# A change to a kernel

A Trainium2 kernel in raw Bass. Each change is traced through the code before it is run; then its result is given, and at the end why.

## The inputs

The reference program's inputs, by name, type and shape:

~~~text
L0_attn_x: float32 [1, 2048, 128]
L0_attn_Wq: float32 [128, 128]
L0_attn_bq: float32 [128]
L0_attn_Wk: float32 [128, 128]
L0_attn_bk: float32 [128]
L0_attn_Wv: float32 [128, 128]
L0_attn_bv: float32 [128]
L0_attn_Wo: float32 [128, 128]
L0_attn_bo: float32 [128]
L0_ffn_router_w: float32 [16, 128]
L0_ffn_gate_up_proj: float32 [16, 128, 256]
L0_ffn_down_proj: float32 [16, 128, 128]
L0_ffn_shared_gate_w: float32 [512, 128]
L0_ffn_shared_up_w: float32 [512, 128]
L0_ffn_shared_down_w: float32 [128, 512]
L0_c: float32 [1, 128]
L0_wmod: float32 [128, 768]
L1_attn_Wk: float32 [128, 16]
L1_attn_Wv: float32 [128, 16]
L1_attn_Wq: float32 [8, 128, 16]
L1_attn_Wp: float32 [128, 128]
L1_attn_bp: float32 [128]
L1_ffn_W_r: float32 [128, 128]
L1_ffn_W_k: float32 [128, 128]
L1_ffn_W_v: float32 [128, 128]
L1_ffn_mu_r: float32 [128]
L1_ffn_mu_k: float32 [128]
L1_c: float32 [1, 128]
L1_wmod: float32 [128, 768]
~~~

## The kernel

This version passes the check below. Parts that the changes do not touch are left out, as marked.

~~~python
import concourse.bass as bass
from concourse import mybir
from contextlib import ExitStack
F32 = mybir.dt.float32
BF16 = mybir.dt.bfloat16
U32 = mybir.dt.uint32
I32 = mybir.dt.int32
ALU = mybir.AluOpType
ACT = mybir.ActivationFunctionType
AX = mybir.AxisListType
S = 2048
CH = 512
EPS = 1e-5
NEG = -1e30
LEAD = {(L, u): 5 if L == 0 or u == 7 else 4 if u > 4 else 3 for L, n in ((0, 16), (1, 8)) for u in range(n)}
MOST = (3, 5)
LAG = 1
STORED = (16 * 7, 16 * 5)
LOADED = {"k": 96, "q": 192, "k1": 48, "q1": 96}
PARTS = {("k", c): 2 for c in range(4)} | {("q", 0): 2}
PICKED = (("k", 0), ("q", 0))
PART_OF = {"k": (0, 1, 2, 0, 1, 0), "q": (0, 0, 0, 1, 1, 2)}
GROUPS = ((0, 12, 0, 28), (12, 16, 28, 20))
NT = 48
SLOTS = (16, 8)
UNITS = ([(c, q) for c in range(4) for q in range(4)], [(c, q) for c in range(4) for q in range(2)])
DCOLS = (8, 16)
QUADS = (4, 2)
STEPS0 = 256
PO = {n: i + 1 for i, n in enumerate(("ones", "k1", "mh", "id0", "id", "h0", "va", "idb", "mq0", "mq",
                                      "it0", "it1", "ub0", "xp0", "ub"))}
SCALED = {n: i + 1 for i, n in enumerate(("wo", "bo", "bp", "wp", "wvv", "dn"))}
def kts(L, u):
    return 16 if L == 0 else 4 * (UNITS[1][u][0] + 1)
def first_col(L, u, kt):
    return 0 if L == 0 else max(0, 128 * (kt - 4 * UNITS[1][u][0]))
def score_tiles(L, u):
    if L == 0:
        pairs = [(qt, kb) for kb in range(4) for qt in range(4)] if u == 0 else [(qt, kb) for qt in range(4) for kb in range(4)]
        return [(qt, pair, kb) for qt, kb in pairs for pair in range(2)]
    return [(qt, pair, kb) for qt in range(4) for kb in range(UNITS[1][u][0] + 1) for pair in range(2)]
class Plan:
    def __init__(self):
        self.order, self.turn, self.used, self.over, self.full, self.fills = [], {}, {}, {}, {}, {}
        self.slot, self.split_eng, self.xh_prev, self.pv = {}, {}, {}, {}
        self.wide, self.masks = set(), {}
        self.xb = self.pvs = self.s_next = self.t_next = self.tails = 0
        self.xh_key = [None, None]
        self.n_eng = {"dv": 0, "po": 0}
        self.gate = {}
    def stage(self, *a):
        self.order.append(a)
    def take(self, key, bank, over=(), filled=True):
        n = self.used.get(bank, 0)
        self.used[bank] = n + 1
        if filled:
            self.full[key] = self.fills[bank] = self.fills.get(bank, 0) + 1
        self.turn[key] = (bank, n)
        if over:
            self.over[key] = [(b, self.used.get(b, 0)) for b in over]
    def next_t(self):
        self.t_next += 1
        return f"T{(self.t_next - 1) % 3}"
    def norm(self, st, c):
        if st in (0, 3):
            self.xh_prev[st, c] = self.xh_key[c % 2]
        self.stage("norm", st, c)
    def turn_h(self, st, c, bank, over=()):
        self.take(("turn", st, c), bank, over)
        if st in (0, 3):
            self.xh_key[c % 2] = ("turn", st, c)
        self.stage("turn", st, c)
    def project(self, kind, c, bank, half=None):
        self.slot[kind, c] = len(self.slot)
        self.take((kind, c), bank)
        self.stage("project", kind, c, half)
    def split(self, kind, c, eng):
        self.n_eng[eng] += 1
        self.split_eng[kind, c] = (eng, self.n_eng[eng])
        self.stage("split", kind, c)
def make_plan():
    P = Plan()
    loads = []
    def load_slabs():
        while loads:
            kind, c = loads.pop(0)
            if (kind, c) not in PICKED:
                P.stage("load", kind, c, 0)
    def load_rest(*chunks):
        for kind, c in chunks:
            P.stage("load", kind, c, 1)
    def project(kind, c, bank):
        P.project(kind, c, bank)
    def split(kind, c, eng):
        P.split(kind, c, eng)
        loads.append((kind, c))
    later, after, light = {}, {}, {}
    ready = {}
    def at(step, *fns, book=later):
        for fn in fns:
            book.setdefault(step, []).append(fn)
    def at_side(step, *fns):
        at(step, *fns, book=light)
    def beside(key, *a):
        P.take((key,) + a, P.next_t())
        P.stage(key, *a)
    def next_s():
        P.s_next += 1
        return f"S{(P.s_next - 1) % 2}"
    def between(key, *a):
        b = next_s()
        P.take((key,) + a, b, (b + "a", b + "b"))
        if key in ("up", "m1"):
            P.gate[(key,) + a] = len(P.gate) + 1
        P.stage(key, *a)
    def project_q(c, half):
        if half == 0:
            P.project("q", c, P.next_t(), half)
        else:
            P.stage("project", "q", c, half)
            P.split("q", c, "po")
            at_side(16 * c + 2, lambda: P.stage("load", "q", c, 0))
    def scaled_weights():
        beside("bias_v")
        P.stage("scale")
        for c in range(4):
            P.xb += 1
            P.stage("bias0", c)
    def route(s, c, wait=3):
        at_side(s, lambda: P.stage("stats", 1, c))
        at_side(s + 0.5, lambda: P.norm(1, c))
        at(s + wait, lambda: P.turn_h(1, c, P.next_t()))
        at(s + wait + 1, lambda: beside("logits", c))
        at_side(s + wait + 1.5, lambda: P.stage("top", c))
        at_side(s + wait + 2, lambda: P.stage("prep", c))
    def sort(s, g):
        t0, t1 = GROUPS[g][:2]
        at(s, lambda: beside("rank", g))
        for i, t in enumerate((1, 1.5, 2, 2.5, 3, 4)):
            at_side(s + t, lambda i=i: P.stage("place", g, i))
        for k, t in enumerate(range(t0, t1)):
            at_side(s + 3 + k / 2, lambda t=t: P.stage("scatter", g, t))
        for k in range(SLOTS[g]):
            at_side(s + 4.5 + k * (0.5 if g else 0.75), lambda k=k: P.stage("fetch", g, k, P.pvs))
        s += 4 + (t1 - t0) // 2
        at_side(s, lambda: P.stage("sorted", g))
        return s + 2
    def experts(s, g, pace):
        n = GROUPS[g][3] // 2
        def m0(p):
            if p < n:
                beside("m0", g, p)
        def m1(p):
            if 0 <= p < n:
                between("m1", g, p)
        def m2(p):
            if 0 <= p < n:
                beside("m2", g, p)
                for k in (2 * p + SLOTS[g], 2 * p + 1 + SLOTS[g]):
                    if k < GROUPS[g][3]:
                        P.stage("fetch", g, k, P.pvs)
# ... lines 162 to 167 left out
    def shared(s, c, apart):
        for bl in range(4):
            at(s + apart * bl, lambda bl=bl: between("up", c, bl))
        at(s + 4 * apart, lambda: between("down", c))
    def setup1(s, c):
        def accept():
            P.stage("accept", c)
            P.stage("stats", 2, c)
        def turn():
            P.turn_h(2, c, P.next_t())
            P.xb += 1
            P.stage("bias1", c)
        def rows():
            for kind in ("q1", "k1"):
                project(kind, c, P.next_t())
            for kind in ("q1", "k1"):
                split(kind, c, "dv")
            load_slabs()
            ready[c] = now[0] + (4 if c == 3 else 3)
        def values():
            beside("v1", c)
            P.stage("v1_copy", c)
# ... lines 190 to 195 left out
    def mix(s, c):
        def turn():
            P.turn_h(3, c, P.next_t())
            at_side(now[0] + 1, lambda: P.stage("mix_x", c))
            at(now[0] + 2, lambda: beside("mix_k", c), lambda: beside("mix_r", c), book=after)
            at(now[0] + 4, lambda: beside("mix_v", c), book=after)
        at_side(s + 1, lambda: P.stage("stats", 3, c))
        at_side(s + 3, lambda: P.norm(3, c))
        at(s + 5, turn, book=after)
    def after_chunk(L, c, t):
# ... lines 206 to 209 left out
        elif c == 2:
# ... lines 211 to 213 left out
            s = experts(s, 0, 1)
            for i, wait in enumerate((0, 2, 5)):
                at_side(s + wait, lambda i=i: P.stage("gather", i))
            shared(s - 1, 1, 1)
# ... lines 218 to 246 left out
    for kind, pair, bank in (("k", 0, "S0a"), ("q", 0, "S0b"), ("k", 1, "S1b"), ("q", 1, "S1a")):
# ... lines 248 to 256 left out
    def values(c):
        P.take(("v", c), ("O", "T2")[c % 2])
        P.stage("values", c)
# ... lines 260 to 274 left out
    def may_begin(L, u):
        return L == 0 or ready.get(UNITS[1][u][0], now[0] + 1) <= now[0]
    def may_score():
        if si[0] >= len(tiles):
            return False
        return may_begin(*tiles[si[0]][:2])
    def emit_s():
        if not may_score():
            return
        t = tiles[si[0]]
        si[0] += 1
        L, u = t[:2]
        between("s", *t)
        if si[0] == len(tiles) or tiles[si[0]][:2] != (L, u):
            P.stage("neg", L, u)
            def neg_turn():
                P.take(("neg", L, u), P.next_t())
                P.stage("neg_turn", L, u)
                out[L, u] = 1
            urgent.append((now[0] + 2, neg_turn))
    def tail(d):
        banks = ("O", "T0", "O", "T1", "T0", "O") + ("S0a", "S1a", "T2", "S0b", "S1b", "T0", "T1", "O") * 4
        parts = ("os", "o_turn", "w_turn", "y", "norm", "turn", "mix_x", "mix_k", "mix_r", "mix_v")
        for j in range(4):
            if 0 <= d - j < len(parts):
                part = parts[d - j]
                if part not in ("os", "norm", "mix_x"):
                    b = banks[P.tails]
                    P.take(("tail", part, j), b, (b[:2],) if b[0] == "S" else ())
                    P.tails += 1
                P.stage("tail", part, j)
    def finish(L, u):
        c, quad = UNITS[L][u]
        last = quad == QUADS[L] - 1
        if (L, u) == units[-1]:
            for d in range(3, 13):
                tail(d)
            return
        P.stage("os", L, u)
        def o_turn():
            (between if L == 1 and u < 6 else beside)("o_turn", L, u)
            if last:
                at(now[0] + (2 if u < 15 else 1), w_turn)
        def w_turn():
            beside("w_turn", L, c)
            at(now[0] + 1, y)
        def y():
            P.take(("y", L, c), P.next_t())
            P.stage("y", L, c, P.xb)
            after_chunk(L, c, now[0])
        at(now[0] + 2, o_turn)
# ... lines 326 to 358 left out
    def do_light(half=0):
        for k in sorted(k for k in light if k <= now[0] + half):
            for fn in light.pop(k):
                fn()
    def do_later():
        if urgent and urgent[0][0] <= now[0]:
            urgent.pop(0)[1]()
            return
        for book in (later, after):
            k = min(book, default=now[0] + 1)
            if k <= now[0]:
                fn = book[k].pop(0)
                if not book[k]:
                    book.pop(k)
                fn()
                return
    def rate(L, J):
        k = 0
        for J2 in range(J, min(J + 24, len(steps))):
            due = sum(n for n, s0, of in zip(many, starts, units) if s0 - LEAD[of] <= J2 and may_begin(*of))
            k = max(k, -(-(due - si[0]) // (J2 - J + 1)))
        return min(k, MOST[L]) if may_score() else 0
# ... lines 381 to 395 left out
        elif i in (5, 7, 9, 11, 13, 15):
# ... lines 397 to 409 left out
        elif i in (25, 27, 29, 31):
# ... lines 411 to 419 left out
        L, u, _ = steps[min(J, len(steps) - 1)]
# ... lines 421 to 460 left out
    def __init__(self, engine, own):
        self.engine, self.own, self.n, self.met = engine, own, 0, {}
    def wait_ge(self, sem, value):
        if self.met.get(sem.name, 0) < value:
            self.engine.wait_ge(sem, value)
            self.met[sem.name] = value
    def tick(self, instruction):
        instruction.then_inc(self.own, 1)
        self.n += 1
    def settle(self):
        self.wait_ge(self.own, self.n)
def adaln_two_layers(nc, A, out):
    ctx = ExitStack()
    P = make_plan()
    order, turn = P.order, P.turn
    with ctx:
        def sb(name, shape, dt=F32):
            return ctx.enter_context(nc.sbuf_tensor(name, shape, dt))
        def pb(name, shape):
            return ctx.enter_context(nc.psum_tensor(name, shape, F32))
        def sem(name):
            return ctx.enter_context(nc.semaphore(name))
# ... lines 483 to 490 left out
        hT = sb("hT", [128, 1 + S])
        xh = sb("xh", [128, 8, 128])
        PT = [sb(f"PT{i}", [128, 1024]) for i in range(4)]
# ... lines 494 to 510 left out
        idf = sb("idf", [128, 128])
# ... lines 512 to 518 left out
        XP = sb("XP", [128, 16, 128])
        OH = sb("OH", [128, 16, 16])
        OHb = sb("OHb", [128, 16, 16], BF16)
        Ub = sb("Ub", [128, 128], BF16)
        onesb = sb("onesb", [128, 128], BF16)
        LT = sb("LT", [128, 16, 16])
        iti = sb("iti", [128, 33], I32)
        itf = sb("itf", [128, 33])
        k128 = sb("k128", [128, 16])
        posu = sb("posu", [128, 16], U32)
        idxu = sb("idxu", [128, NT], U32)
        sgT, suT = sb("sgT", [128, CH]), sb("suT", [128, CH])
        sdT = sb("sdT", [128, 4, 128])
        wk1, wv1 = sb("wk1", [128, 16]), sb("wv1", [128, 16])
        wq1 = sb("wq1", [128, 128])
        wp1 = sb("wp1", [128, 128])
        wr, wkk, wvv = (sb(n, [128, 128]) for n in ("wr", "wkk", "wvv"))
        mur, muk, omr, omk = (sb(n, [128, 1]) for n in ("mur", "muk", "omr", "omk"))
        desc = sb("desc", [128, 16])
        cc = sb("cc", [128, 2])
        csg = sb("csg", [128, 2])
        cs = sb("cs", [128, 2])
        mc = sb("mc", [128, 2, 4])
        gB = sb("gB", [128, 4, 128])
        gH = sb("gH", [128, 2, 128])
        rows = sb("rows", [128, 2, 128])
        half_score = sb("half_score", [128, 16])
        kv = sb("kv", [128, 584])
        rk = sb("rk", [128, 208])
        rt = sb("rt", [128, 12, 16])
        lg, eq, wv_ = (rt[:, 4 * i:4 * i + 4, :] for i in range(3))
        lm = sb("lm", [128, 16])
        wm = sb("wm", [128, 4])
        Sb = {r: pb(r, [128, 2, CH]) for r in ("S0", "S1")}
        BANK = {r: pb(r, [128, CH])[:, :] for r in ("T0", "T1", "T2", "O")}
# ... lines 554 to 556 left out
        sorted_x = [nc.dram_tensor(f"sorted_x{g}", [GROUPS[g][3] * 128, 128], F32).ap() for g in range(2)]
        sorted_y = [nc.dram_tensor(f"sorted_y{g}", [GROUPS[g][3] * 128, 128], F32).ap() for g in range(2)]
        scratch = {n: nc.dram_tensor(f"rows_{n}", [3, 16 if n == "k1" else 128, S], BF16).ap() for n in ("q", "k", "q1", "k1")}
# ... lines 560 to 565 left out
        XS = Vf[:, 0:3584].rearrange("p (i n) -> p i n", n=128)
# ... lines 567 to 571 left out
        mt = Kf[:, 0:20 * CH].bitcast(F32).rearrange("p (a n) -> p a n", n=CH)
# ... lines 573 to 576 left out
        F_SPLIT = {0: PT[0][:, 0:CH], 1: PT[0][:, CH:], 2: Os[:, 0, :]}
        def split_memory(kind, c):
            n = P.slot[kind, c]
            rows = 16 if kind == "k1" else 128
            if n < 3:
                return n, 0, F_SPLIT[n][0:rows], PT[1 + n][0:rows, 0:768].bitcast(BF16).rearrange("p (s n) -> p s n", s=3)
            first = 3 if n % 2 else 4
            return 3 + n % 2, (n - first) // 2, qf[0:rows, n % 2, :], q3[0:rows, n % 2, :, :]
# ... lines 585 to 587 left out
        po_const, dv_const, late_made = sem("po_const"), sem("dv_const"), sem("late_made")
# ... lines 589 to 595 left out
        low_parts = {"dv": sem("low_parts_dv"), "po": sem("low_parts_po")}
# ... lines 597 to 612 left out
        mix_x_act, mix_xk, mix_xr, mix_kk, mix_out, stored = (
            sem(n) for n in ("mix_x_act", "mix_xk", "mix_xr", "mix_kk", "mix_out", "stored"))
        xd = A["L0_attn_x"].rearrange("a (t p) n -> p (a t) n", p=128)
        off = lambda v: bass.IndirectOffsetOnAxis(ap=v, axis=0)
        def col(v):
            return v.rearrange("(n a) -> n a", a=1)
        def hc(c, a=0, b=CH):
            return hT[:, 1 + CH * c + a:1 + CH * c + b]
        def x_hat(s, t):
            return XP[:, t, :] if s in (1, 2) else xh[:, t % 8, :]
        def four(c):
            return slice(4 * c, 4 * c + 4)
        def global_unit(L, u):
            return u + 16 * L
        def step_no(L, j):
            return j + STEPS0 * L
        def shift_rows(L, u, h4):
            c, quad = UNITS[L][u]
            if L == 0:
                first = 64 * (h4 % 2) + 48
                return Qs[first:first + 3, 2 * quad + h4 // 2, CH * c:CH * c + CH]
            return Q1[96:99, 4 * quad + h4, CH * c:CH * c + CH]
        def tile(v, j):
            return v[:, 128 * j:128 * j + 128]
        def load_q(e, c, par, heads, loaded):
            cols = slice(CH * c, CH * c + CH)
            for j, part in enumerate((0, 0, 0, 1, 1, 2)):
                r0 = 64 * par + 8 * j
                src = scratch["q"][part, :, cols].rearrange("(d two h) n -> two d h n", two=2, h=8)[par]
                e.dma_start(Qs[r0:r0 + 8, heads, cols], src[:, heads, :]).then_inc(loaded, 16)
        def late_loads():
            return ((woT[:, :], A["L0_attn_Wo"]),
                    (boB[:, :], A["L0_attn_bo"].partition_broadcast(128)),
                    (bpB[:, :], A["L1_attn_bp"].partition_broadcast(128)),
                    (rwT[:, :], A["L0_ffn_router_w"]),
                    (sgT[:, :], A["L0_ffn_shared_gate_w"]), (suT[:, :], A["L0_ffn_shared_up_w"]),
                    (sdT[:, :, :], A["L0_ffn_shared_down_w"].rearrange("(b f) h -> f b h", f=128)),
                    (wk1[:, :], A["L1_attn_Wk"]), (wv1[:, :], A["L1_attn_Wv"]),
                    (wq1[:, :], A["L1_attn_Wq"].rearrange("c d q -> c (d q)")),
                    (wp1[:, :], A["L1_attn_Wp"]),
                    (wr[:, :], A["L1_ffn_W_r"]), (wkk[:, :], A["L1_ffn_W_k"]), (wvv[:, :], A["L1_ffn_W_v"]),
                    (mur[:, :], col(A["L1_ffn_mu_r"])), (muk[:, :], col(A["L1_ffn_mu_k"])))
        LD_W1 = 16 * 16
        def w_of(g, k):
            return Wt[g][k % SLOTS[g]]
        def two_before(g, p):
            return (g, p - 2) if p >= 2 else (0, GROUPS[0][3] // 2 - 2 + p) if g else None
        def two_tiles(v):
            return v.rearrange("p (k n) -> p k n", k=2)
        def pe_program(e):
            pe = Program(e, None)
            def opened(key):
                b, n = turn[key]
                pe.wait_ge(bank_free[b], n)
                for other, m in P.over.get(key, ()):
                    pe.wait_ge(bank_free[other], m)
                return BANK[b], bank_full[b]
            def done(key):
                b, n = turn[key]
                pe.wait_ge(bank_free[b], n + 1)
            def rows_in(c, quad, pair, kb):
                for kind, chunk in (("k", kb), ("q", c)):
                    if chunk == 0 and quad == 0:
                        done(("pick", kind, pair))
                    else:
                        pe.wait_ge(rows_loaded[kind, chunk, int(quad > 0 and (kind, chunk) in PARTS)], LOADED[kind])
            for name, *a in order:
# ... lines 680 to 786 left out
                elif name == "neg_turn":
                    L, u = a
                    U = global_unit(L, u)
# ... lines 790 to 796 left out
                elif name == "st":
# ... lines 798 to 805 left out
                    U = global_unit(L, u)
# ... lines 807 to 876 left out
                elif name == "tail" and ("tail",) + tuple(a) in turn:
                    part, j = a
                    bank, full = opened(("tail", part, j))
                    out_ = bank[:, 0:128]
                    if part == "o_turn":
                        done(("o_more", j) if j else ("o", 1, 7))
                        e.transpose(out_, tile(Os[:, 1, :], j), idf[:, :]).then_inc(full, 1)
                    elif part == "w_turn":
                        done(("tail", "o_turn", j))
                        e.transpose(out_, vw[:, 1, j, :], idf[:, :]).then_inc(full, 1)
                    elif part == "y":
                        done(("tail", "w_turn", j))
                        e.matmul(out_, tile(vwT[:, 1, :], j), wp1[:, :], start=True, stop=True).then_inc(full, 1)
                    elif part == "turn":
                        pe.wait_ge(ln_normed[3], 3 + j + 1)
                        e.transpose(out_, x_hat(3, 12 + j), idf[:, :]).then_inc(full, 1)
                    elif part == "mix_k":
                        pe.wait_ge(mix_xk, 3 + j + 1)
                        e.matmul(out_, wkk[:, :], tile(mt[:, 6, :], j), start=True, stop=True).then_inc(full, 1)
                    elif part == "mix_r":
                        pe.wait_ge(mix_xr, 3 + j + 1)
                        e.matmul(out_, tile(mt[:, 5, :], j), wr[:, :], start=True, stop=True).then_inc(full, 1)
                    else:
                        pe.wait_ge(mix_kk, 3 + j + 1)
                        e.matmul(out_, tile(mt[:, 7, :], j), wvv[:, :], start=True, stop=True).then_inc(full, 1)
                elif name == "logits":
                    (c,) = a
                    bank, full = opened(("logits", c))
                    done(("turn", 1, c))
                    pe.wait_ge(ld_w1, LD_W1)
                    for j in range(4):
                        m = e.matmul(bank[:, 16 * j:16 * j + 16], hc(c, 128 * j, 128 * j + 128), rwT[:, :], start=True, stop=True)
                    m.then_inc(full, 1)
                elif name == "up":
                    c, bl = a
                    done(("turn", 1, c))
                    pe.wait_ge(ld_w1, LD_W1)
                    _, full = opened(("up", c, bl))
                    two = Sb[turn["up", c, bl][0]]
                    e.matmul(two[:, 0, :], sgT[:, 128 * bl:128 * bl + 128], hc(c), start=True, stop=True).then_inc(gate_made, 1)
                    e.matmul(two[:, 1, :], suT[:, 128 * bl:128 * bl + 128], hc(c), start=True, stop=True).then_inc(full, 1)
                elif name == "down":
                    (c,) = a
# ... lines 920 to 970 left out
                elif name == "mix_k":
                    (c,) = a
                    bank, full = opened(("mix_k", c))
                    pe.wait_ge(mix_xk, c + 1)
                    e.matmul(bank[:, :], wkk[:, :], mt[:, 5 * (c % 2) + 1, :], start=True, stop=True).then_inc(full, 1)
                elif name == "mix_r":
                    (c,) = a
                    bank, full = opened(("mix_r", c))
                    pe.wait_ge(mix_xr, c + 1)
                    for j in range(4):
                        m = e.matmul(bank[:, 128 * j:128 * j + 128], mt[:, 5 * (c % 2), 128 * j:128 * j + 128], wr[:, :], start=True, stop=True)
# ... lines 982 to 990 left out
        def dv_program(e):
            dv = Program(e, dv_own)
            def filled(key):
                b, n = turn[key]
                dv.wait_ge(bank_full[b], P.full[key])
                return BANK[b], bank_free[b]
            def done(key):
                b, n = turn[key]
                dv.wait_ge(bank_free[b], n + 1)
            def passed(key):
                b, n = turn[key]
                dv.wait_ge(bank_full[b], P.full[key])
# ... lines 1003 to 1013 left out
            for name, *a in order:
# ... lines 1015 to 1064 left out
                elif name == "split":
                    kind, c = a
                    eng, k = P.split_eng[kind, c]
                    if eng == "dv":
# ... lines 1069 to 1073 left out
                        dv.settle()
                        e.tensor_tensor(parts[:, 2, :], f, parts[:, 1, :], ALU.subtract).then_inc(low_parts["dv"], 1)
                elif name == "pick" and a[0] == "q":
                    kind, pair = a
                    bank, free = filled(("pick", kind, pair))
                    e.tensor_copy(Qs[0:112, pair, 0:CH], bank[0:112, :]).then_inc(free, 1)
                elif name == "tail":
                    part, j = a
                    t = 12 + j
                    if part == "os" and j:
                        dv.wait_ge(pv_done, P.pv["tail", j])
                        if j == 1:
                            done(("o", 1, 7))
# ... lines 1087 to 1097 left out
                        e.tensor_tensor(vw[:, 1, j, 64:128].rearrange("p (g d) -> p g d", d=16), Mq[:, :, 0:16],
                                        rl[:, 1, 4 * j:4 * j + 4].unsqueeze(2).to_broadcast([128, 4, 16]), ALU.mult).then_inc(free, 1)
                    elif part == "y":
                        bank, free = filled(("tail", part, j))
                        dv.wait_ge(x_biased, P.xb)
                        e.tensor_tensor(xs[:, t, :], xs[:, t, :], bank[:, 0:128], ALU.add).then_inc(free, 1)
                        done(("tail", part, j))
                        dv.tick(e.bn_stats(st[:, t, :], xs[:, t, :]))
                        dv.settle()
                        e.bn_aggr(mv[:, t, :], st[:, t, :]).then_inc(ln_stats[3], 1)
                    elif part == "norm":
                        dv.wait_ge(ln_scale[3], 3 + j + 1)
                        if j == 0:
                            passed(("turn", 3, 1))
                        e.tensor_scalar(x_hat(3, t), xs[:, t, :], mv[:, t, 0:1], rs[:, t:t + 1], ALU.subtract, ALU.mult).then_inc(ln_normed[3], 1)
                    elif part == "mix_x":
                        hp = hT[:, CH * 3 + 128 * j:CH * 3 + 128 * j + 128]
                        for i, w, made in ((1, omk, mix_xk), (0, omr, mix_xr)):
                            dv.wait_ge(mix_x_act, 6 + 2 * j + 2 - i)
                            v = tile(mt[:, 5 + i, :], j)
                            e.scalar_tensor_tensor(v, hp, w[:, 0:1], v, ALU.mult, ALU.add).then_inc(made, 1)
                    elif part == "mix_v":
                        bank, free = filled(("tail", part, j))
                        done(("tail", "mix_r", j))
                        v = tile(mt[:, 9, :], j)
                        e.scalar_tensor_tensor(v, tile(mt[:, 8, :], j), 1.0, bank[:, 0:128], ALU.add, ALU.mult).then_inc(free, 1)
                        done(("tail", part, j))
                        e.tensor_tensor(xs[:, t, :], xs[:, t, :], v, ALU.add).then_inc(mix_out, 1)
                elif name == "s":
                    L, u, qt, pair, kb = a
                    _, free = filled(("s",) + tuple(a))
                    two = Sb[turn[("s",) + tuple(a)][0]]
                    n = CH if L == 0 or kb < UNITS[1][u][0] else 128 * (qt + 1)
                    h0 = 4 * qt + 2 * pair
                    e.tensor_reduce(mx[:, u % 2, h0:h0 + 2, kb], two[:, :, 0:n], AX.X, ALU.max).then_inc(free, 1)
                elif name == "neg":
# ... lines 1134 to 1136 left out
                    U = global_unit(L, u)
# ... lines 1138 to 1166 left out
                elif name == "top":
# ... lines 1168 to 1174 left out
                    dv.settle()
                    dv.wait_ge(late_made, 2)
                    dv.tick(e.tensor_tensor(wv_, eq, b4(desc[:, :].unsqueeze(1)), ALU.mult))
                    dv.settle()
# ... lines 1179 to 1292 left out
        def ac_program(e):
            ac = Program(e, None)
            def filled(key):
                b, n = turn[key]
                ac.wait_ge(bank_full[b], P.full[key])
                return BANK[b], bank_free[b]
            def done(key):
                b, n = turn[key]
                ac.wait_ge(bank_free[b], n + 1)
            def passed(key):
                b, n = turn[key]
                ac.wait_ge(bank_full[b], P.full[key])
            e.dma_start(cc[:, 0:1], A["L0_c"].rearrange("a n -> n a")).then_inc(ld_c, 16)
            e.dma_start(cc[:, 1:2], A["L1_c"].rearrange("a n -> n a")).then_inc(ld_c, 16)
            e.dma_start(wm_sb[0][:, 0:256], A["L0_wmod"][:, 0:256]).then_inc(ld_wa, 16)
            ups = []
            for name, *a in order:
                if name == "silu":
                    ac.wait_ge(ld_c, 32)
                    e.activation(csg[:, :], cc[:, :], ACT.Tanh, scale=0.5).then_inc(silu_half, 1)
                elif name == "turn":
                    s, c = a
                    bank, free = filled(("turn", s, c))
                    done(("mod", 0 if s == 0 else 1))
                    layer, k = s // 2, 2 * (s % 2)
                    e.activation(hc(c), bank, ACT.Identity, bias=mc[:, layer, k:k + 1], scale=mc[:, layer, k + 1:k + 2]).then_inc(free, 1)
                elif name == "project" and a[2] != 0:
                    kind, c, _ = a
                    bank, free = filled((kind, c))
                    slot, k, f, parts = split_memory(kind, c)
                    ac.wait_ge(rows_stored[slot], 16 * k)
                    n_rows = 16 if kind == "k1" else 128
                    if kind == "q":
                        ac.wait_ge(bq_scaled, 1)
                        e.activation(f, bank, ACT.Identity, bias=bqs[:, :], scale=8.0 ** -0.5).then_inc(free, 1)
                    elif kind == "k":
                        ac.wait_ge(ld_w0, 64)
                        e.activation(f, bank, ACT.Identity, bias=bk[:, :], scale=1.0).then_inc(free, 1)
                    else:
                        e.activation(f, bank[0:n_rows], ACT.Copy, scale=1.0 if kind == "k1" else 128.0 ** -0.5).then_inc(free, 1)
                    done((kind, c))
                    e.activation(parts[:, 0, :], f, ACT.Copy).then_inc(high_part, 1)
                elif name == "pick" and a[0] == "k":
                    kind, pair = a
                    bank, free = filled(("pick", kind, pair))
                    e.activation(Ks[0:112, pair, 0:CH], bank[0:112, :], ACT.Copy).then_inc(free, 1)
                elif name == "values":
                    (c,) = a
                    bank, free = filled(("v", c))
                    e.activation(Va[:, four(c), :, 0:8], bank.rearrange("p (t h d) -> p t h d", t=4, h=16), ACT.Copy).then_inc(free, 1)
                elif name == "gates":
                    bank, free = filled(("gates",))
                    e.activation(gf, bank, ACT.Copy).then_inc(free, 1)
                elif name == "bias_v":
                    bank, free = filled(("bias_v",))
                    e.activation(bvb[:, :], bank[:, 0:128], ACT.Copy).then_inc(free, 1)
                elif name == "rows":
                    bank, free = filled(("rows",))
                    e.activation(rows[:, 0, :], bank[:, 0:128], ACT.Copy)
                    e.activation(rows[:, 1, :], bank[:, 128:256], ACT.Copy, bias=1.0).then_inc(free, 1)
                elif name == "neg_turn":
                    L, u = a
                    bank, free = filled(("neg", L, u))
                    U = global_unit(L, u)
                    if U >= 2:
                        ac.wait_ge(shift_in[(U - 2) % 4], 64 * ((U - 2) // 4 + 1))
                    e.activation(nrow[:, U % 2, :], bank.bitcast(BF16)[0:12, 0:CH], ACT.Copy).then_inc(free, 1)
                elif name == "st":
                    L, j, u, kt, pair = a
                    J = step_no(L, j)
                    lo = first_col(L, u, kt)
                    if (L, j, pair) in P.wide:
                        _, free = filled(("st", L, j, 2 * pair))
                        ac.wait_ge(pv_done, J - 1)
                        both = PT[(2 * j + pair) % 4][:, :].rearrange("p (i n) -> p i n", i=2)[:, :, lo:CH]
                        e.activation(both, Sb[turn["st", L, j, 2 * pair][0]][:, :, lo:CH], ACT.Exp).then_inc(free, 1)
                        continue
                    for i in range(2):
                        bank, free = filled(("st", L, j, 2 * pair + i))
                        if J >= 2:
                            ac.wait_ge(pv_done, J - 1)
                        e.activation(PT[(2 * j + pair) % 4][:, CH * i + lo:CH * i + CH], bank[:, lo:CH], ACT.Exp).then_inc(free, 1)
                elif name == "tail":
                    part, j = a
                    if part == "os" and j == 0:
                        ac.wait_ge(pv_done, P.pv["tail", 0])
                        passed(("o_turn", 1, 5))
                        e.activation(Os[:, 1, :], Ob, ACT.Copy).then_inc(bank_free["O"], 1)
                    elif part == "w_turn":
                        bank, free = filled(("tail", part, j))
                        passed(("y", 1, 1))
                        e.activation(tile(vwT[:, 1, :], j), bank[:, 0:128], ACT.Copy).then_inc(free, 1)
                    elif part == "turn":
                        bank, free = filled(("tail", part, j))
                        e.activation(hc(3, 128 * j, 128 * j + 128), bank[:, 0:128], ACT.Identity, bias=mc[:, 1, 2:3], scale=mc[:, 1, 3:4]).then_inc(free, 1)
                    elif part == "mix_x":
                        done(("tail", "turn", j))
                        done(("mix_v", 1))
                        ac.wait_ge(mix_out, 2)
                        e.activation(tile(mt[:, 6, :], j), hc(3, 128 * j, 128 * j + 128), ACT.Copy, scale=muk[:, 0:1]).then_inc(mix_x_act, 1)
                        e.activation(tile(mt[:, 5, :], j), hc(3, 128 * j, 128 * j + 128), ACT.Copy, scale=mur[:, 0:1]).then_inc(mix_x_act, 1)
                    elif part == "mix_k":
                        bank, free = filled(("tail", part, j))
                        v = tile(mt[:, 7, :], j)
                        e.activation(v, bank[:, 0:128], ACT.Relu).then_inc(free, 1)
                        done(("tail", part, j))
                        e.activation(v, v, ACT.Square).then_inc(mix_kk, 1)
                    elif part == "mix_r":
                        bank, free = filled(("tail", part, j))
                        e.activation(tile(mt[:, 8, :], j), bank[:, 0:128], ACT.Tanh, scale=0.5).then_inc(free, 1)
                elif name == "os":
                    L, u = a
                    U = global_unit(L, u)
                    ac.wait_ge(pv_done, P.pv[L, u])
                    if U >= 2:
                        passed(("o_turn",) + (((0, U - 2) if U - 2 < 16 else (1, U - 18))))
                    e.activation(Os[:, u % 2, :], Ob, ACT.Copy).then_inc(bank_free["O"], 1)
                elif name == "w_turn":
                    L, c = a
# ... lines 1412 to 1414 left out
                    elif L == 1:
                        passed(("y", 0, c + 2))
                    e.activation(vwT[:, c % 2, :], bank, ACT.Copy).then_inc(free, 1)
                elif name == "o_turn":
                    L, u = a
                    if L == 0:
                        bank, free = filled(("o_turn", L, u))
                        if u >= 2:
                            ac.wait_ge(vw_made, u - 1)
                        e.activation(om[:, u % 2, :, :], bank.rearrange("p (x w) -> p x w", w=32)[:, :, 0:9], ACT.Copy).then_inc(free, 1)
                elif name == "y":
                    L, c, _ = a
                    if L == 0:
                        bank, free = filled(("y", L, c))
                        e.activation(vw[:, c % 2, :, :].rearrange("p q n -> p (q n)"), bank, ACT.Copy).then_inc(free, 1)
                elif name == "logits":
                    (c,) = a
                    bank, free = filled(("logits", c))
                    if c:
                        ac.wait_ge(one_hot, c)
                    e.activation(lg, bank[:, 0:64].rearrange("p (t n) -> p t n", t=4), ACT.Copy).then_inc(free, 1)
                elif name == "prep":
                    (c,) = a
                    ac.wait_ge(one_hot, c + 1)
                    e.activation(half_score[:, four(c)], lm[:, four(c)], ACT.Tanh, scale=0.5).then_inc(score, 1)
                elif name == "rank":
                    (g,) = a
                    bank, free = filled(("rank", g))
                    if g:
                        ac.wait_ge(expert_rows, g)
                    e.activation(rk[:, :], bank[:, 0:208], ACT.Copy).then_inc(free, 1)
                elif name == "up":
                    c, bl = a
                    ac.wait_ge(gate_made, P.gate["up", c, bl])
                    if ups:
                        done(("up",) + ups[-1])
                    ups.append((c, bl))
                    e.activation(bsg, Sb[turn["up", c, bl][0]][:, 0, :], ACT.Tanh, scale=0.5).then_inc(gate_tanh, 1)
                elif name == "m0":
                    g, p = a
                    bank, free = filled(("m0", g, p))
                    if two_before(g, p):
                        passed(("m1",) + two_before(g, p))
                    e.activation(hS[p % 2], bank[:, 0:256], ACT.Copy).then_inc(free, 1)
                elif name == "m1":
                    g, p = a
                    ac.wait_ge(gate_made, P.gate["m1", g, p])
                    if two_before(g, p):
                        done(("m1",) + two_before(g, p))
                    e.activation(tS[p % 2], Sb[turn["m1", g, p][0]][:, 0, 0:256], ACT.Tanh, scale=0.5).then_inc(gate_tanh, 1)
                elif name == "m2":
                    g, p = a
                    bank, free = filled(("m2", g, p))
                    e.activation(XS[:, 2 * p:2 * p + 2, :], two_tiles(bank[:, 0:256]), ACT.Copy, scale=0.5).then_inc(free, 1)
                elif name == "mix_x":
                    (c,) = a
# ... lines 1471 to 1474 left out
                    if c >= 2:
                        done(("mix_v", c - 2))
                        ac.wait_ge(mix_out, c - 1)
                    ac.wait_ge(late_made, 4)
                    ac.wait_ge(po_const, PO["h0"])
# ... lines 1480 to 1490 left out
        def po_program(e):
            po = Program(e, po_own)
            def done(key):
                b, n = turn[key]
                po.wait_ge(bank_free[b], n + 1)
            def passed(key):
                b, n = turn[key]
                po.wait_ge(bank_full[b], P.full[key])
# ... lines 1499 to 1502 left out
            e.memset(mh[:, :], -0.5).then_inc(po_const, 1)
            e.memset(idf[:, :], 0.0).then_inc(po_const, 1)
            po.wait_ge(po_const, PO["id0"])
            e.affine_select(out=idf[:, :], in_=idf[:, :], compare_op=ALU.not_equal, fill=1.0, base=0, pattern=[[-1, 128]],
                            channel_multiplier=1).then_inc(po_const, 1)
            e.memset(hT[:, 0:1], 0.0).then_inc(po_const, 1)
            e.memset(Va[:, :, :, 8:9], 1.0).then_inc(po_const, 1)
            for name, *a in order:
# ... lines 1511 to 1518 left out
                elif name == "split":
                    kind, c = a
                    eng, k = P.split_eng[kind, c]
                    if eng == "po":
# ... lines 1523 to 1527 left out
                        po.settle()
                        e.tensor_tensor(parts[:, 2, :], f, parts[:, 1, :], ALU.subtract).then_inc(low_parts["po"], 1)
                elif name == "st" and (a[0], a[1], a[4]) in P.masks:
                    L, j, u, kt, pair = a
# ... lines 1532 to 1544 left out
                elif name == "constants":
                    po.wait_ge(po_const, PO["id"])
                    e.tensor_copy(idb[:, :], idf[:, :]).then_inc(po_const, 1)
                elif name == "late_pool":
                    e.memset(mq[:, :], 0.0).then_inc(po_const, 1)
# ... lines 1550 to 1561 left out
                elif name == "late_constants":
                    e.memset(V1[:, :, :], 1.0).then_inc(late_made, 1)
                    for n in range(16):
                        m = e.memset(desc[:, n:n + 1], float(16 - n))
                    m.then_inc(late_made, 1)
                    po.wait_ge(po_const, PO["ub"])
                    po.tick(e.memset(LT[:, :, :], 1.0))
                    e.tensor_copy(itf[:, :], iti[:, :]).then_inc(late_made, 1)
                    po.wait_ge(late_made, 3)
                    e.tensor_scalar(k128[:, :], itf[:, 0:16], 128.0, None, ALU.mult)
                    po.settle()
                    e.affine_select(out=LT[:, :, :], in_=LT[:, :, :], compare_op=ALU.is_gt, fill=0.0, base=0, pattern=[[1, 16], [-1, 16]],
                                    channel_multiplier=0)
                    po.wait_ge(ld_w1, LD_W1)
                    e.tensor_scalar(omr[:, :], mur[:, :], -1.0, 1.0, ALU.mult, ALU.add)
                    e.tensor_scalar(omk[:, :], muk[:, :], -1.0, 1.0, ALU.mult, ALU.add).then_inc(late_made, 1)
                elif name == "broadcast":
                    po.wait_ge(silu_done, 1)
                    po.wait_ge(dv_const, 1)
                    for l in range(2):
                        m = e.tensor_scalar(cb[:, l, :], onesf[:, :], cs[:, l:l + 1], None, ALU.mult)
                    m.then_inc(cb_made, 1)
                    po.wait_ge(ld_v, 32)
                    e.tensor_scalar(bvb[:, :], onesf[:, :], bv[:, 0:1], None, ALU.mult).then_inc(bv_made, 1)
                elif name == "gate_values":
                    done(("gates",))
                    sign, size = gt[:, 0:CH], gt[:, CH:]
                    po.tick(e.tensor_scalar(sign, gf, 0.0, 2.0, ALU.is_ge, ALU.mult))
                    po.settle()
                    po.tick(e.tensor_scalar(sign, sign, -1.0, None, ALU.add))
                    po.settle()
# ... lines 1593 to 1620 left out
                elif name == "neg":
                    L, u = a
                    po.wait_ge(neg_max, global_unit(L, u) + 1)
                    U = global_unit(L, u)
# ... lines 1625 to 1702 left out
        def sp_program(e):
            sp = Program(e, None)
            def done(key):
                b, n = turn[key]
                sp.wait_ge(bank_free[b], n + 1)
            def passed(key):
                b, n = turn[key]
                sp.wait_ge(bank_full[b], P.full[key])
# ... lines 1711 to 1719 left out
            for name, *a in order:
# ... lines 1721 to 1765 left out
                elif name == "neg_turn":
                    L, u = a
                    U = global_unit(L, u)
# ... lines 1769 to 1806 left out
        def _(e):
            sp_program(e)
        @block.tensor
        def _(e):
            pe_program(e)
        @block.vector
        def _(e):
            dv_program(e)
        @block.scalar
        def _(e):
            ac_program(e)
        @block.gpsimd
        def _(e):
            po_program(e)
_TURNED = ('L0_attn_Wq', 'L0_attn_Wk', 'L0_attn_Wv', 'L0_attn_Wo', 'L0_ffn_router_w', 'L0_ffn_shared_gate_w',
           'L0_ffn_shared_up_w', 'L0_ffn_shared_down_w', 'L1_ffn_W_r', 'L1_ffn_W_k', 'L1_ffn_W_v')
def kernel(**inputs):
# ... lines 1824 to 1832 left out
    for name in given:
# ... lines 1834 to 1840 left out
        args[name] = nc.dram_tensor(f"in_{name}", a.shape, _mybir.dt.from_np(a.dtype), kind="ExternalInput").ap()
    o = nc.dram_tensor("out_0", (1, 2048, 128), _mybir.dt.float32, kind="ExternalOutput").ap()
# ... lines 1843 to 1846 left out
~~~

## The check

Each version is built for the chip and then run in the instruction-level simulator with its race detector on. The run must end, and the outputs must be finite and agree with the reference within bounds. A version can fail by a data race, a semaphore race, a deadlock, NaN or inf, wrong values, a read of memory that it has not written, or a refusal by the build. The simulator fills memory that was never written with NaN and refuses most reads of bytes that still belong to an earlier tile. The race detector takes semaphore waits and drains, with what follows from them, as order. Queue order serves between TensorE's matmuls and transposes, except in the row-tile case below; on another engine it does not order a compute instruction's write after an earlier compute instruction's read, whatever the distance. It also counts as data races, when nothing orders them, two engines on one PSUM bank and 32-partition quadrant, reads included; two matmuls from different row tiles of one tiling mode into one bank and quadrant; and two Pool instructions in which different Q7 cores both read or both write the same 16 partitions, the cores being counted from each operand's start partition. A wait on an engine's compute instruction covers its earlier compute instructions. Most reads of SBUF or PSUM bytes last written under another tensor's name are refused, padding included.

## Change 1, to the kernel above

~~~diff
--- before.py
+++ after.py
@@ -294,11 +294,11 @@
             urgent.append((now[0] + 2, neg_turn))
     def tail(d):
         banks = ("O", "T0", "O", "T1", "T0", "O") + ("S0a", "S1a", "T2", "S0b", "S1b", "T0", "T1", "O") * 4
-        parts = ("os", "o_turn", "w_turn", "y", "norm", "turn", "mix_x", "mix_k", "mix_r", "mix_v")
+        parts = ("os", "o_turn", "w_turn", "y", "norm", "turn", "mix_k", "mix_r", "mix_v")
         for j in range(4):
             if 0 <= d - j < len(parts):
                 part = parts[d - j]
-                if part not in ("os", "norm", "mix_x"):
+                if part not in ("os", "norm"):
                     b = banks[P.tails]
                     P.take(("tail", part, j), b, (b[:2],) if b[0] == "S" else ())
                     P.tails += 1
@@ -307,7 +307,7 @@
         c, quad = UNITS[L][u]
         last = quad == QUADS[L] - 1
         if (L, u) == units[-1]:
-            for d in range(3, 13):
+            for d in range(3, 12):
                 tail(d)
             return
         P.stage("os", L, u)
@@ -535,6 +535,7 @@
         wr, wkk, wvv = (sb(n, [128, 128]) for n in ("wr", "wkk", "wvv"))
         mur, muk, omr, omk = (sb(n, [128, 1]) for n in ("mur", "muk", "omr", "omk"))
         desc = sb("desc", [128, 16])
+        mm = sb("mm", [128, 4])
         cc = sb("cc", [128, 2])
         csg = sb("csg", [128, 2])
         cs = sb("cs", [128, 2])
@@ -889,12 +890,13 @@
                         e.matmul(out_, tile(vwT[:, 1, :], j), wp1[:, :], start=True, stop=True).then_inc(full, 1)
                     elif part == "turn":
                         pe.wait_ge(ln_normed[3], 3 + j + 1)
-                        e.transpose(out_, x_hat(3, 12 + j), idf[:, :]).then_inc(full, 1)
+                        e.transpose(bank[:, 1:129], x_hat(3, 12 + j), idf[:, :])
+                        e.matmul(bank[:, 0:1], x_hat(3, 11 + j), idf[:, 127:128], start=True, stop=True).then_inc(full, 1)
                     elif part == "mix_k":
                         pe.wait_ge(mix_xk, 3 + j + 1)
                         e.matmul(out_, wkk[:, :], tile(mt[:, 6, :], j), start=True, stop=True).then_inc(full, 1)
                     elif part == "mix_r":
-                        pe.wait_ge(mix_xr, 3 + j + 1)
+                        done(("tail", "turn", j))
                         e.matmul(out_, tile(mt[:, 5, :], j), wr[:, :], start=True, stop=True).then_inc(full, 1)
                     else:
                         pe.wait_ge(mix_kk, 3 + j + 1)
@@ -1110,12 +1112,12 @@
                         if j == 0:
                             passed(("turn", 3, 1))
                         e.tensor_scalar(x_hat(3, t), xs[:, t, :], mv[:, t, 0:1], rs[:, t:t + 1], ALU.subtract, ALU.mult).then_inc(ln_normed[3], 1)
-                    elif part == "mix_x":
-                        hp = hT[:, CH * 3 + 128 * j:CH * 3 + 128 * j + 128]
-                        for i, w, made in ((1, omk, mix_xk), (0, omr, mix_xr)):
+                    elif part == "turn":
+                        bank, free = filled(("tail", part, j))
+                        for i, share, made in ((1, 2, mix_xk), (0, 3, free)):
                             dv.wait_ge(mix_x_act, 6 + 2 * j + 2 - i)
                             v = tile(mt[:, 5 + i, :], j)
-                            e.scalar_tensor_tensor(v, hp, w[:, 0:1], v, ALU.mult, ALU.add).then_inc(made, 1)
+                            e.scalar_tensor_tensor(v, bank[:, 0:128], mm[:, share:share + 1], v, ALU.mult, ALU.add).then_inc(made, 1)
                     elif part == "mix_v":
                         bank, free = filled(("tail", part, j))
                         done(("tail", "mix_r", j))
@@ -1383,14 +1385,13 @@
                         passed(("y", 1, 1))
                         e.activation(tile(vwT[:, 1, :], j), bank[:, 0:128], ACT.Copy).then_inc(free, 1)
                     elif part == "turn":
-                        bank, free = filled(("tail", part, j))
-                        e.activation(hc(3, 128 * j, 128 * j + 128), bank[:, 0:128], ACT.Identity, bias=mc[:, 1, 2:3], scale=mc[:, 1, 3:4]).then_inc(free, 1)
-                    elif part == "mix_x":
-                        done(("tail", "turn", j))
+                        bank, _ = filled(("tail", part, j))
                         done(("mix_v", 1))
                         ac.wait_ge(mix_out, 2)
-                        e.activation(tile(mt[:, 6, :], j), hc(3, 128 * j, 128 * j + 128), ACT.Copy, scale=muk[:, 0:1]).then_inc(mix_x_act, 1)
-                        e.activation(tile(mt[:, 5, :], j), hc(3, 128 * j, 128 * j + 128), ACT.Copy, scale=mur[:, 0:1]).then_inc(mix_x_act, 1)
+                        ac.wait_ge(late_made, 4)
+                        for i in range(2):
+                            e.activation(tile(mt[:, 6 - i, :], j), bank[:, 1:129], ACT.Identity, bias=mc[:, 1, 2:3],
+                                         scale=mm[:, i:i + 1]).then_inc(mix_x_act, 1)
                     elif part == "mix_k":
                         bank, free = filled(("tail", part, j))
                         v = tile(mt[:, 7, :], j)
@@ -1574,7 +1575,12 @@
                                     channel_multiplier=0)
                     po.wait_ge(ld_w1, LD_W1)
                     e.tensor_scalar(omr[:, :], mur[:, :], -1.0, 1.0, ALU.mult, ALU.add)
-                    e.tensor_scalar(omk[:, :], muk[:, :], -1.0, 1.0, ALU.mult, ALU.add).then_inc(late_made, 1)
+                    po.tick(e.tensor_scalar(omk[:, :], muk[:, :], -1.0, 1.0, ALU.mult, ALU.add))
+                    po.settle()
+                    done(("mod", 1))
+                    for i, share in enumerate((muk, mur, omk, omr)):
+                        m = e.tensor_tensor(mm[:, i:i + 1], share[:, :], mc[:, 1, 3:4], ALU.mult)
+                    m.then_inc(late_made, 1)
                 elif name == "broadcast":
                     po.wait_ge(silu_done, 1)
                     po.wait_ge(dv_const, 1)
~~~

### Trace

1. The diff, hunk by hunk.
- `tail`: drops "mix_x" from `parts`, ten entries to nine, and from the list of parts that take no bank.
- `finish`: `range(3, 13)` becomes `range(3, 12)`.
- New SBUF tensor `mm`, [128, 4] fp32.
- TensorE tail "turn": transpose into `bank[:, 1:129]` plus a one-column matmul into `bank[:, 0:1]`. Tail "mix_r" waits `done(("tail", "turn", j))` instead of `mix_xr`.
- VectorE: "mix_x" becomes "turn", reading PSUM `bank[:, 0:128]` and `mm` columns 2 and 3; increments are `mix_xk` and the bank's `free`.
- ScalarE: "turn" and "mix_x" merge. It reads PSUM `bank[:, 1:129]` twice, writes `mt` tiles 6 and 5, and increments `mix_x_act` twice.
- Pool "late_constants": `omk` becomes a tick, then a settle, then `done(("mod", 1))`, then four multiplies into `mm`; `late_made` rises on the last.

2. Stage list. Part index is d - j. The last part has index 8, so j = 3 reaches it at d = 11, the last value of `range(3, 12)`. Part j = 0 "turn" is at d = 5, j = 1 at d = 6, j = 3 at d = 8. For each j the parts keep their order. Both old and new lists take seven banks per j (o_turn, w_turn, y, turn, mix_k, mix_r, mix_v), 28 in all, against 6 + 32 = 38 entries in `banks`. No index overruns.

3. Does the algebra hold? The old result for k is muk*h + omk*h_prev with h = scale*x + bias. The new ScalarE result is (muk*scale)*x + bias, to which VectorE adds (omk*scale)*x_prev. Since muk + omk = 1, bias is counted once. ScalarE i = 0 writes tile 6 with `mm[:, 0]` (muk), and i = 1 writes tile 5 with `mm[:, 1]` (mur). VectorE i = 1 touches tile 6 with share 2 (omk), and i = 0 touches tile 5 with share 3 (omr). The pairing closes on `enumerate((muk, mur, omk, omr))`.

4. Does column 0 hold the previous token? The matmul computes lhsT.T @ rhs with lhsT = `x_hat(3, 11 + j)` and rhs = `idf[:, 127:128]`, giving token 127 of the preceding tile for every feature. For j = 0 that is tile 11, `xh[:, 3, :]`. The tail writes tiles 12 to 15, slots 4 to 7, so slot 3 survives. `pe.wait_ge(ln_normed[3], 3 + j + 1)` covers chunks 0 to 2 and this tail's norm, and for j = 1 it covers tile 12 as well. `bank[:, 0:128]` is then x shifted by one token.

5. Does the second TensorE write harm the transpose? The matmul has `start=True`, which the Trainium skill's PSUM page says clears has_written bits over the bank, not data. Columns 1 to 128 keep their bytes, and nothing accumulates afterwards. Both instructions write fp32 inside one 512-column bank, and `full` rises on the second; matmuls complete in order, so it covers the transpose.

6. Pool and `mm`. `omr` and `omk` are followed by `po.settle()` on the tick of `omk`, which covers the earlier `omr` on that engine. `done(("mod", 1))` orders the read of `mc[:, 1, 3:4]`, the same wait ScalarE uses for turns with s > 0. The four columns are written before `late_made` reaches 4: V1 is 1, desc is 2, itf is 3, the last multiply is 4. ScalarE waits `late_made` 4. VectorE gets it through `mix_x_act`, which rises only after ScalarE passed that wait. All `mm` operands are SBUF, legal for Pool. Whether "mod" 1 could be held behind this Pool stage depends on where `late_constants` is staged, in lines left out; nothing printed makes such a cycle.

7. Removed waits. ScalarE's `done(("tail", "turn", j))` went because the `hT` write it guarded went too; `done(("mix_v", 1))` and `mix_out` 2 moved ahead of the tile writes. Tail "mix_r" now waits for the bank's free, which VectorE raises on its i = 0 instruction, the writer of tile 5. `done` asks n + 1 and exactly one `free` increment exists for this turn. The TensorE read of tile 5 is ordered.

8. The `turn` bank's two readers, for j = 0. ScalarE, after `filled`, issues:
- i = 0: reads `bank[:, 1:129]`, writes tile 6, `mix_x_act` goes from 6 to 7.
- i = 1: reads `bank[:, 1:129]`, writes tile 5, `mix_x_act` goes from 7 to 8.

VectorE, after its own `filled` on the same count, runs `for i, share, made in ((1, 2, mix_xk), (0, 3, free))`:
- i = 1: `dv.wait_ge(mix_x_act, 6 + 2 * j + 2 - i)` waits for 6 + 0 + 2 - 1 = 7, then reads `bank[:, 0:128]` from PSUM.
- i = 0: waits for 8, then reads again.

Is the first VectorE read ordered against ScalarE's second activation? At 7 only the first activation is known finished. The second is next on ScalarE's queue, carries no further wait, and reads columns 1 to 128 on all 128 partitions of the same bank. VectorE reads columns 0 to 127 there. Neither waits for the other: ScalarE waits for none of VectorE's reads of that turn, and VectorE's wait for 8 comes after its first read is issued.

9. Is that a counted conflict? The check counts two engines on one PSUM bank and quadrant, reads included. The skill's PSUM page agrees that a ScalarE read with a VectorE read raises `PSUM_COLLISION`, even at disjoint columns. In the old code the same staggered wait was harmless, because both engines read `hT` in SBUF there and worked on different `mt` tiles.

10. Other trips. For j = 1 the waits are 9 and 10 against increments 9 and 10; for j = 3 they are 13 and 14. The gap repeats each time. The `met` record cannot hide a stronger wait: VectorE has met at most 8 before j = 1 waits for 9. Other waits between the two VectorE reads do not exist. Could an earlier wait by VectorE cover the second activation of the same j? No: `filled` is on TensorE's increment only.

11. Remaining accesses. The VectorE operation has one PSUM tensor, one SBUF tensor and an SBUF scalar, which is legal. TensorE's next use of the bank waits for `free`, which follows `mix_x_act` 8 + 2j, so both ScalarE reads are over by then.

12. Weighing. The values come out right and every `mm` byte is written first. The unordered ScalarE and VectorE reads of the "turn" bank are present for every j, on printed lines, and rest on no timing accident since no wait orders them. A Pool cycle is only conceivable and unsupported. The forecast is a data race, a PSUM bank conflict between ScalarE's second activation and VectorE's first `scalar_tensor_tensor` in tail "turn", first met at j = 0.

Verdict before the run: it fails with a data race (chance of passing: 4 in 100).

### Result

The version failed with a data race.

~~~text
PsumBankConflict: PSUM bank conflict (core 0): DVE READ(S0) and the earlier Activation READ(S0) both use PSUM bank 1, partitions 0-31, and nothing orders them: the earlier instruction is Activation instruction #1563 and engine DVE is only synchronized with Activation instructions through #1562.
Prior Instruction I-15124 : ACT Activation out=[dt.float32@Ks_set+2560:[[8192, 128], [1, 128]]] in=[dt.float32@S0_set+513:[[1024, 128], [1, 128]], dt.float32@mc_set+6:[[8, 128], [1, 1]], dt.float32@mm_set+1:[[4, 128], [1, 1]], 0] func=ActivationFunctionType.Identity  update:S[mix_x_act]++1
Current Instruction I-11524 : DVE TensorScalarPtr wait:S[mix_x_act]>=7 out=[dt.float32@Ks_set+3072:[[8192, 128], [1, 128]]] in=[dt.float32@S0_set+512:[[1024, 128], [1, 128]], dt.float32@mm_set+2:[[4, 128], [1, 1]], dt.float32@Ks_set+3072:[[8192, 128], [1, 128]]] op0=AluOpType.mult reverse0=False op1=AluOpType.add reverse1=False apply_transpose=False is_tensor_scalar_addr=False is_scalar_tensor_tensor=True is_tensor_tensor_scan=False negate_second_output=False  update:S[mix_xk]++1
~~~

## Trying a fix

Step 8 found this. Activation #1563, reading S0_set+513, is the j = 0 tile 5 activation; DVE's read of S0_set+512 waits only for mix_x_act>=7, covering #1562. The repair is to make VectorE's first PSUM read wait for both activations, at every j.

~~~diff
--- before.py
+++ after.py
@@ -1116,5 +1116,5 @@
                         bank, free = filled(("tail", part, j))
                         for i, share, made in ((1, 2, mix_xk), (0, 3, free)):
-                            dv.wait_ge(mix_x_act, 6 + 2 * j + 2 - i)
+                            dv.wait_ge(mix_x_act, 6 + 2 * j + 2)
                             v = tile(mt[:, 5 + i, :], j)
                             e.scalar_tensor_tensor(v, bank[:, 0:128], mm[:, share:share + 1], v, ALU.mult, ALU.add).then_inc(made, 1)
~~~

At j = 0 both VectorE reads now follow count 8, and at j = 3 count 14, so both ScalarE reads of the bank are over. ScalarE raises those counts without waiting for VectorE's reads of that turn, so no cycle appears. No increment or allocation changes. The remaining risk is a fault hidden behind the first one, such as the wait on mod in left-out staging or the one-column matmul's values; the printed order supports neither. Chance of passing: 90 in 100.

The patched version passed the check.

The run confirms that waiting for `6 + 2 * j + 2` on both trips orders VectorE's reads after both activations, and that no second fault shows in the simulator; the patched version was not run on a chip. The patch cures the fault. It gives up only the overlap of VectorE's first operation with ScalarE's second activation. The second trip's wait is now redundant, and `met` skips it.

## Why change 1 failed

The deciding rule, in the check and the Trainium skill's PSUM page, is that two engines may not use one bank and quadrant unordered, reads included. In the original kernel the same staggered count was safe: both engines read `hT` in SBUF, and the first count handed over the finished `mt` tile 6 while ScalarE wrote tile 5. A chip would be harmed if the reads overlapped: the page reports `PSUM_COLLISION` and mostly wrong data.

The trace in hindsight. Steps 8 and 9 decided it, and both hold: step 8 finds the unordered pair and step 9 applies the bank rule to reads. Recounted: 28 bank takes against 38 entries and, before the patch, waits for 9 and 10 at j = 1 and for 13 and 14 at j = 3. Step 6 left the placing of `late_constants` to unprinted lines. The patched version keeps that `done(("mod", 1))`, the one-column matmul of step 4 and the `mm` columns, so its pass settles those doubts for the simulator.

To carry over. When two engines read an operand and a change moves it from SBUF to PSUM, recheck each staggered semaphore count between them. A count that handed over one finished result is no longer enough by itself where the engine that raised it accesses the same bank and quadrant again afterwards. Each access of one engine to that bank and quadrant must be ordered before or after each access of the other, reads included, by that count or by another wait.
